# A change to a kernel

A Trainium2 kernel in raw Bass. Each change is traced through the code before it is run; then its result is given, and at the end why.

## The inputs

From the reference program:

~~~python
kernel_name = 'mk_sandwich_d1_jaxref_r8_130b8c'
~~~

The reference program's inputs, by name, type and shape:

~~~text
L0_attn_x: float32 [16, 512, 128]
L0_attn_Wq: float32 [128, 128]
L0_attn_bq: float32 [128]
L0_attn_Wk: float32 [128, 128]
L0_attn_bk: float32 [128]
L0_attn_Wv: float32 [128, 128]
L0_attn_bv: float32 [128]
L0_attn_Wp: float32 [128, 128]
L0_attn_bp: float32 [128]
L0_ffn_gate_w: float32 [128, 16]
L0_ffn_gate_b: float32 [16]
L0_ffn_w1: float32 [16, 128, 176]
L0_ffn_b1: float32 [16, 176]
L0_ffn_w3: float32 [16, 128, 176]
L0_ffn_b3: float32 [16, 176]
L0_ffn_w2: float32 [16, 176, 128]
L0_ffn_b2: float32 [16, 128]
L0_ffn_sw1: float32 [128, 352]
L0_ffn_sb1: float32 [352]
L0_ffn_sw3: float32 [128, 352]
L0_ffn_sb3: float32 [352]
L0_ffn_sw2: float32 [352, 128]
L0_ffn_sb2: float32 [128]
~~~

## The kernel

This version passes the check below. Parts that the changes do not touch are left out, as marked.

~~~python
from contextlib import ExitStack
import numpy as np
import concourse.bass as bass
from concourse import mybir
F32 = mybir.dt.float32
BF16 = mybir.dt.bfloat16
U32 = mybir.dt.uint32
I32 = mybir.dt.int32
ALU = mybir.AluOpType
ACT = mybir.ActivationFunctionType
AX = mybir.AxisListType
P = 128
NT = 4
NH, HS = 16, 8
HG = 4
NG = NH // HG
NPART = 3
ROWS = NPART * NPART * HS
SROWS = ROWS + NPART
# ... lines 20 to 24 left out
def free_ap(ap, dims, offset=0):
    return bass.AP(ap.tensor, ap.offset + offset, [list(ap.ap[0])] + [list(d) for d in dims])
class Steps:
    def __init__(self, sem, per):
        self.sem, self.per, self.k, self.base = sem, per, 0, 0
# ... lines 30 to 38 left out
def wait(eng, sem, value):
    if isinstance(value, int) and value <= 0:
        return
    eng.wait_ge(sem, value)
# ... lines 43 to 45 left out
P1_N = len(P1_UNITS) * NG
P2_N = len(P2_UNITS)
LN_STEPS = 2 * NT
C_STEPS = NT * TOPK + LN_STEPS + NT
Z_STEPS = LN_STEPS + NT - 1
SLOTS = [
    "s0 last_v s1 X V last_heads s2 s3 late_p Q cos mask0 Y v0 s4 W s5 s6 late_p sin0 s7 sin1 late_p mask1 s8 "
    "s9 mask2 mask3 late_p v1 s10 zstats zrstd M1 v2",
    "s0 s1 sin2 mask0 p s2 s3 p v3 mask1 s4 s5 sin3 p s6 mask2 v0 s7 mask3 Z p s8 p s9 heads stats s10 v1 v2",
    "s0 p p s1 s2 p residual s3 s4 p R mask0 rstats s5 s6 v3 p p s7 s8 heads mask1 v0 s9 p p v1 rrstd s10 M0 "
    "p mask2 rnormal T mask3 v2",
    "s0 s1 v3 p normal s2 s3 rX s4 p rstd mask0 s5 p mask1 third0 s6 third1 choose s7 v0 rL second p mask2 s8 "
# ... lines 58 to 64 stand in the diff
MISC_STEPS = ("heads", "M")
class Step:
    def __init__(self, what, offset, group, n, unit):
        self.what, self.offset, self.group, self.n, self.unit = what, offset, group, n, unit
def schedule():
    steps, passed, units = [], 0, 0
    for slot, text in enumerate(SLOTS):
        for word in text.split():
            what = word.rstrip("0123456789")
            offset = OFFSET[word] if word in OFFSET else OFFSET[what]
            n = int(word[len(what):] or 0)
            group = slot
            if what in ("last_v", "last_heads"):
                n, group, what = NT - 1, NG - 1, what[len("last_"):]
            elif word == "v3" or what == "heads":
                group = slot - 1
            elif what == "late_p":
                what, n, passed = "p", P1_N - LATE + passed, passed + 1
            elif what == "p":
                n, passed = passed - LATE, passed + 1
            unit = None
            if what in WIDE_STEPS:
                unit, units = units, units + 1
            steps.append(Step(what, offset, group, n, unit))
    assert passed == P1_N and units % 2 == 0
    return steps
STEPS = schedule()
WIDE_USES = [s for s in STEPS if s.unit is not None]
GATE_UNIT = next(s.unit for s in STEPS if s.what == "rL") % 2
MISC_USES = [s for s in STEPS if s.what in MISC_STEPS]
def program(nc, x, Wq, bq, Wk, bk, Wv, bv, Wp, bp, gate_w, gate_b, w1, b1, w3, b3, w2, b2,
            sw1, sb1, sw3, sb3, sw2, sb2, cos, sin, out):
    B, T, C = x.shape
# ... lines 98 to 101 left out
    TS = B * NT * TOPK
    NBLK = -(-(TS + E) // BG) * BG
    assert T == NT * P and C == P and B % 2 == 0
    EARLY = 5 * B // 8
    assert EARLY % 2 == 0 and B - EARLY <= EARLY - 3
    SCALE = 1.0 / float(np.sqrt(HS))
    ctx = ExitStack()
    with ctx:
        def sb(name, shape, dt=F32):
            return ctx.enter_context(nc.sbuf_tensor(name, shape, dt))
        def sem(name):
            return ctx.enter_context(nc.semaphore(name))
        x1 = nc.dram_tensor("x1_scratch", [B, T, C], F32, kind="Internal").ap()
        xT_d = nc.dram_tensor("transposed_scratch", [P, B, T], F32, kind="Internal").ap()
        xn_d = nc.dram_tensor("normalised_scratch", [B, T, C], F32, kind="Internal").ap()
# ... lines 117 to 122 stand in the diff
        misc = ctx.enter_context(nc.psum_tensor("misc", [P, 512], F32))
        ident = sb("ident", [P, P])
        identb = sb("identb", [P, P], BF16)
        maskneg = sb("maskneg", [P, P], BF16)
        cos_sb = sb("cos_sb", [P, NT, HS])
        sin_sb = sb("sin_sb", [P, NT, HS])
        wqkv = sb("wqkv", [P, 3 * P])
        wp = sb("wp", [P, P])
# ... lines 131 to 133 left out
        xt = sb("xt", [P, NT, P])
        xr = sb("xr", [P, NT, P])
        st = sb("st", [P, NT, 6])
        mv = sb("mv", [P, NT, 2])
        rstd = sb("rstd", [P, NT])
        vareps = sb("vareps", [P, NT])
        vareps2 = sb("vareps2", [P, NT])
        vareps3 = sb("vareps3", [P, NT])
        mhalf = sb("mhalf", [P, NT])
        st2 = sb("st2", [P, NT, 6])
# ... lines 144 to 150 stand in the diff
        rot = sb("rot", [P, NT, 2, P])
        rest = sb("rest", [P, 2, T])
        parts = sb("parts", [P, 2, NPART, T], BF16)
        qk4 = sb("qk4", [P, 4, NH, T], BF16)
        q4 = [qk4[0:96, n, :, :] for n in range(2)]
        k4 = [qk4[0:96, 2 + n, :, :] for n in range(2)]
        vext = [sb(f"vext{n}", [P, NT, NH, 32]) for n in range(2)]
        mx = sb("mx", [P, NH, NT])
        mrest = sb("mrest", [NH // 2 * NT, P])
        mparts = [sb(f"mparts{n}", [NH // 2 * NT, NPART, P], BF16) for n in range(2)]
        prob = [sb(f"prob{k}", [P, HG, T - k * P]) for k in range(NT)]
        oT = sb("oT", [P, T])
        rinv = sb("rinv", [P, NT, HG])
        y = sb("y", [P, NT, P])
        yT = sb("yT", [P, T])
# ... lines 166 to 171 left out
        rows_filled = sem("rows_filled")
        x_in = sem("x_in")
        xn_step = sem("xn_step")
        xn_ready = sem("xn_ready")
        r_centred = sem("r_centred")
        x_vareps = sem("x_vareps")
        x_rstd = sem("x_rstd")
# ... lines 179 to 181 left out
        xnT_ready = sem("xnT_ready")
        v_made = sem("v_made")
        qk_made = sem("qk_made")
        v_ready = sem("v_ready")
        qk_biased = sem("qk_biased")
        rope_cos = sem("rope_cos")
        rope_sin = sem("rope_sin")
        rotated = sem("rotated")
        qk_transposed = sem("qk_transposed")
        part1_ready = sem("part1_ready")
# ... lines 192 to 198 stand in the diff
        m_step = [sem("m_step_low"), sem("m_step_high")]
        m_ready = [sem("m_ready_low"), sem("m_ready_high")]
        m_in = [sem("m_in_low"), sem("m_in_high")]
        p2_scores = sem("p2_scores")
        exp_done = sem("exp_done")
        masked = sem("masked")
        pv_done = sem("pv_done")
        heads_copied = sem("heads_copied")
        heads_transposed = sem("heads_transposed")
        rinv_ready = sem("rinv_ready")
        y_ready = sem("y_ready")
        y_transposed = sem("y_transposed")
        yT_ready = sem("yT_ready")
        projected = sem("projected")
        xr_in = sem("xr_in")
        z_biased = sem("z_biased")
        z_step = sem("z_step")
# ... lines 216 to 229 stand in the diff
                body(2 * pair + 1, 1)
            for i in range(B - 4, B + 1):
                body(i)
        def exists(i, offset):
            return not isinstance(i, int) or 0 <= i + offset < B
        def last_use(i, at, uses, every):
            back = 0
            while True:
# ... lines 238 to 244 stand in the diff
        def unit_free(eng, i, step):
            read_by = dict(V=v_ready, X=xnT_ready, Q=qk_biased, Y=yT_ready, W=z_biased, T=rest_ready,
                           rX=r_xT_ready, rL=r_biased)
            last = last_use(i, step.unit, WIDE_USES, 2)
            if last is not None and last[1].what == "p":
                eng.wait_ge(p1_max, last[0] * P1_N + last[1].n + 1)
            elif last is not None:
                eng.wait_ge(read_by[last[1].what], last[0] + 1)
        def misc_free(eng, i, step):
            last = last_use(i, MISC_USES.index(step), MISC_USES, 1)
            if last is not None and last[1].what == "heads":
                eng.wait_ge(y_ready, last[0] * NG + last[1].group + 1)
            elif last is not None:
                eng.wait_ge(m_ready[last[1].n], last[0] + 1)
        def apart(eng):
# ... lines 260 to 265 stand in the diff
                                       + " ".join("abcd"[:len(tensor.shape) - 1]) + ")") if len(tensor.shape) > 2 else tensor[:]
            if flat.dtype != dtype:
                flat = flat.bitcast(dtype)
            steps = [int(np.prod(dims[n + 1:])) for n in range(len(dims))]
            return free_ap(flat, [[a, b] for a, b in zip(steps, dims)], offset)
        w13_sb = sb("w13_sb", [P, E, 2 * INTER])
        w2_sb = sb("w2_sb", [HALF, E, 2, P])
        sw1_sb = sb("sw1_sb", [P, NCH * HALF])
# ... lines 274 to 283 left out
        before = sb("before", [P, P], BF16)
        upto = sb("upto", [E, E], BF16)
        onesb = sb("onesb", [P, P], BF16)
        bias_rows = view(qk4, BF16, [E, WIDE], (B + 2 * NCH) * T * 2)[0:NPART]
        bias_f = view(rest, F32, [WIDE])[0:E]
        bias_rest = view(rest, F32, [WIDE], WIDE)[0:E]
        bias_parts = view(parts, BF16, [NPART, WIDE])[0:E]
        xT_all = view(qk4, F32, [B, T])
# ... lines 292 to 302 left out
        earlier = view(vext[0], BF16, [TS, E])
# ... lines 304 to 319 left out
        s_aT = [[view(qk4, F32, [T], B * T + (n * NCH + c) * T)[0:HALF] for c in range(NCH)] for n in range(2)]
        s_h = [view(prob[1], F32, [T], n * T)[0:HALF] for n in range(2)]
        s_th = [view(prob[2], F32, [T], n * T)[0:HALF] for n in range(2)]
        s_s = [view(prob[0], F32, [T], n * T)[0:HALF] for n in range(2)]
# ... lines 324 to 328 left out
        e_a = [view(parts, F32, [INTER], n * INTER) for n in range(2)]
        e_aT = [view(parts, F32, [2, P], 2 * INTER + n * 2 * P)[0:HALF] for n in range(2)]
# ... lines 331 to 399 left out
        c_ready = sem("c_ready")
        c_stored = [sem("c_stored_even"), sem("c_stored_odd")]
        N_FW = 16 * 18
        NZ = NBLK // 9
        GROUPS = NBLK // BG
        assert NBLK % 9 == 0 and TS == P and GROUPS % 2 == 0
        sorted_z = sorted_d.rearrange("(z p r) c -> z p (r c)", z=9, p=P)
        sorted_g = sorted_d.rearrange("(g k p) c -> g p k c", p=P, k=BG)
# ... lines 408 to 417 stand in the diff
        def batches(eng, body):
            body(0, 0)
            body(1, 1)
            with eng.Fori(1, B // 2) as pair:
                body(2 * pair, 0)
                body(2 * pair + 1, 1)
        def shared_early(eng, body):
            body(0, 0, True)
# ... lines 426 to 444 left out
        def _(sp):
            for w, s in ((wqkv[:, 0:P], Wq), (wqkv[:, P:2 * P], Wk), (wqkv[:, 2 * P:], Wv), (wp[:], Wp)):
                sp.dma_start(w, s).then_inc(weights_in, 16)
            for n, v in enumerate((bq, bk, bv)):
                sp.dma_start(bqkv_bc[:, n * P:(n + 1) * P], row(v).to_broadcast([P, P])).then_inc(weights_in, 16)
            sp.dma_start(bp_bc[:], row(bp).to_broadcast([P, P])).then_inc(weights_in, 16)
            sp.dma_start(cos_sb[:], cos).then_inc(weights_in, 16)
            sp.dma_start(sin_sb[:], sin).then_inc(weights_in, 16)
            def maxima_in(b, e, half):
                sp.wait_ge(m_ready[half], b + 1)
# ... lines 455 to 472 stand in the diff
                    sp.dma_start(x1_v[i - 1], z[:]).then_inc(x1_out, 16)
                if exists(i, 1):
                    maxima_in(i + 1, 1 - e, 0)
                if exists(i, -1):
                    sp.wait_ge(r_normalised, i)
                    apart(sp)
                    sp.dma_start(xn_v[i - 1], z[:]).then_inc(r_stored, 16)
                    sp.wait_ge(r_xT_ready, i)
                    apart(sp)
                    sp.dma_start(xT_d[:, i - 1, :], yT[:]).then_inc(r_kept, 16)
# ... lines 483 to 498 stand in the diff
            sp.wait_ge(r_stored, 16 * B)
            sp.wait_ge(r_chosen, B)
            def dispatch(b, e):
                if not (isinstance(b, int) and b < 2):
                    sp.wait_ge(d_out[e], until(b, e, 16 * NT * TOPK))
                    apart(sp)
                sp.dma_start(d_xn[e], xn_v[b]).then_inc(d_in[e], 16)
            dispatch(0, 0)
# ... lines 507 to 511 left out
            def block_in(g, e):
                if not (isinstance(g, int) and g < 2):
                    sp.wait_ge(e_transposed, BG * (g - 1))
                    apart(sp)
                sp.dma_start(e_x[e], sorted_g[g]).then_inc(e_in[e], 16)
            def block_out(g, e):
                sp.wait_ge(e_ready, BG * (g + 1))
                apart(sp)
# ... lines 520 to 533 left out
            def combine_in(b, e):
                if not (isinstance(b, int) and b < 2):
                    sp.wait_ge(c_stored[e], until(b, e, 16))
                    apart(sp)
                sp.dma_start(c_x[e], x1_v[b]).then_inc(c_in[e], 16)
                sp.wait_ge(s_stored[e], through(b, e, 16))
                apart(sp)
                sp.dma_start(c_z[e], shared_v[b]).then_inc(c_in[e], 16)
            def combine_out(b, e):
                sp.wait_ge(c_ready, b + 1)
                apart(sp)
# ... lines 545 to 562 left out
        def _(pool):
# ... lines 564 to 580 left out
                                    pattern=[[1, E]], channel_multiplier=-1).then_inc(ident_ready, 1)
            def inverse_deviation(out_, var, added, before, done, sums=vareps):
                apart(pool)
                nc.gpsimd.tensor_scalar(sums[:, 0:out_.shape[1]], var, EPS, None, ALU.add).then_inc(added, 1)
                pool.wait_ge(added, before + 1)
                nc.gpsimd.tensor_tensor(out_, sums[:, 0:out_.shape[1]], mhalf[:, 0:out_.shape[1]],
                                        ALU.pow).then_inc(done, 1)
            def normalised(src, mv_, rstd_, dst, centred, done, b):
                nc.gpsimd.tensor_tensor(dst[:], src[:], free_ap(mv_[:, 0, :], [[2, NT], [0, P]]), ALU.subtract).then_inc(centred, 1)
# ... lines 590 to 596 stand in the diff
                        pool.wait_ge(rows_filled, n + 1)
                for step in STEPS:
                    if not exists(i, step.offset):
                        continue
                    b, n = i + step.offset, step.n
                    if step.what == "rstd":
                        pool.wait_ge(xn_step, (b + 1) * LN_STEPS)
                        inverse_deviation(rstd[:], mv[:].rearrange("p t s -> p (t s)")[:, 1:2 * NT:2], x_vareps, b, x_rstd)
                    elif step.what == "zrstd":
# ... lines 606 to 616 left out
                    elif step.what == "mask":
                        pool.wait_ge(exp_done, b * P2_N * NG + P2_N * step.group + (4, 8, 10, 11)[n])
                        apart(pool)
# ... lines 620 to 622 left out
                    elif step.what == "sin":
                        if n == 0:
                            pool.wait_ge(qk_biased, b + 1)
                            wait(pool, rotated, b)
                        nc.gpsimd.tensor_tensor(
                            free_ap(rb[:, n, :], [[HS, 2 * NH], [2, HS // 2], [1, 2]]),
                            free_ap(qk[:, n, :], [[HS, 2 * NH], [2, HS // 2], [-1, 2]], 1),
                            free_ap(sin_sb[:, n, :], [[0, 2 * NH], [2, HS // 2], [1, 2]]),
                            ALU.mult).then_inc(rope_sin, 1)
                    elif step.what == "R":
                        pool.wait_ge(rope_cos, b + 1)
                        pool.wait_ge(rope_sin, NT * (b + 1))
                        wait(pool, qk_transposed, b)
                        heads_first = [[P, 2 * NT], [HS, NH], [1, HS]]
                        nc.gpsimd.tensor_tensor(free_ap(rot[:, 0, 0, :], [[P, 2 * NT], [1, NH], [NH, HS]]),
# ... lines 638 to 643 left out
                    elif step.what == "third":
                        pool.wait_ge(part2_ready, b + 1)
                        nc.gpsimd.tensor_tensor(parts[:, n, 2, :], rest[:, n, :], parts[:, n, 1, :],
                                                ALU.subtract).then_inc(part3_ready, 1)
# ... lines 648 to 653 left out
            def places_of(b, e, done):
                if not (isinstance(b, int) and b < 2):
                    pool.wait_ge((d_out, c_gathered)[done][e], until(b, e, 16 * NT * TOPK))
                elif done:
                    both(pool, d_out, B, 16 * NT * TOPK)
                apart(pool)
                nc.gpsimd.tensor_copy(places[e][:], place[:].rearrange("p (b n) -> p b n", b=B)[:, b, :]).then_inc(places_ready, 1)
            def dispatch(b, e):
                places_of(b, e, 0)
                pool.wait_ge(places_ready, b + 1)
                pool.wait_ge(d_in[e], through(b, e, 16))
                apart(pool)
                for n in range(NT * TOPK):
                    nc.gpsimd.indirect_dma_start(
                        out=sorted_d[:, :], out_offset=bass.IndirectOffsetOnAxis(ap=places[e][:, n:n + 1], axis=0),
# ... lines 669 to 671 left out
            def gather(b, e):
                places_of(b, e, 1)
                pool.wait_ge(places_ready, B + b + 1)
                apart(pool)
                if not (isinstance(b, int) and b < 2):
                    pool.wait_ge(c_step, (b - 2) * C_STEPS + NT * TOPK)
                    apart(pool)
                for n in range(NT * TOPK):
                    nc.gpsimd.indirect_dma_start(
                        out=c_y[e][:, n, :], out_offset=None, in_=expert_d[:, :],
                        in_offset=bass.IndirectOffsetOnAxis(ap=places[e][:, n:n + 1], axis=0)).then_inc(c_gathered[e], 16)
# ... lines 683 to 699 left out
        def _(act):
            act.wait_ge(x_in, 16)
# ... lines 702 to 710 left out
            for c in range(NCH):
                for col, v in ((sb1_col, sb1), (sb3_col, sb3)):
                    act.dma_start(col[:, c:c + 1], v[c * HALF:(c + 1) * HALF].rearrange("(h o) -> h o", o=1)).then_inc(f_fw, 16)
            act.wait_ge(zero_ready, 1)
            def clear(n):
                act.dma_start(sorted_z[n], free_ap(zeros[:], [[0, NZ], [1, P]])).then_inc(zeroed, 16)
            def body(i, parity=None):
                for step in STEPS:
# ... lines 719 to 724 stand in the diff
                        u = g * P2_N + n
                        N = T - kb * P
                        act.wait_ge(p2_scores, b * P2_N * NG + u + 1)
                        wait(act, pv_done, (b * NG + g - 1) * NT + kb + 1)
                        nc.scalar.activation(free_ap(prob[kb][:, hs_[0], :], [[1, N * len(hs_)]]),
                                             score[u % 2][:, 0:N * len(hs_)],
                                             ACT.Exp, scale=SCALE).then_inc(exp_done, 1)
                    elif step.what == "v" and n == NT - 1:
                        act.wait_ge(pv_done, (b * NG + g + 1) * NT)
                        wait(act, heads_transposed, b * NG + g)
                        nc.scalar.activation(oT[:], heads_ps[:], ACT.Copy).then_inc(heads_copied, 1)
                        if isinstance(b, int) and b < 2:
                            clear(b * NG + g)
                            if b * NG + g == 6:
                                clear(7)
                                clear(8)
                    elif step.what == "Y":
                        act.wait_ge(y_transposed, b + 1)
                        wait(act, r_kept, 16 * b)
                        nc.scalar.activation(yT[:], unit[:, 0, :], ACT.Copy).then_inc(yT_ready, 1)
                    elif step.what == "rX":
                        act.wait_ge(r_transposed, b + 1)
                        nc.scalar.activation(yT[:], unit[:, 0, :], ACT.Copy).then_inc(r_xT_ready, 1)
                    elif step.what == "rexp":
                        act.wait_ge(r_shifted, b + 1)
# ... lines 750 to 761 stand in the diff
                        nc.scalar.activation(parts[:, :, 1, :], rest[:], ACT.Copy).then_inc(part2_ready, 1)
            iterations(act, body)
            act.wait_ge(x1_ready, B)
            act.dma_start(bias_f[:, 0:INTER], b1).then_inc(bias_in, 16)
            act.dma_start(bias_f[:, INTER:2 * INTER], b3).then_inc(bias_in, 16)
            act.dma_start(bias_f[:, 2 * INTER:], b2).then_inc(bias_in, 16)
            def shared_away(b, e):
                act.wait_ge(s_ready, b + 1)
                apart(act)
# ... lines 771 to 773 left out
            def shared(b, e, first):
                for c in range(NCH):
                    n = b * NCH + c
                    act.wait_ge(s_up, n + 1)
                    if not (isinstance(n, int) and n < 2):
# ... lines 779 to 787 left out
            for r in range(NPART):
                act.dma_start(bias_rows[r:r + 1, :, :], bias_parts[:, r, :]).then_inc(bias_in, 16)
            def x_back(n, k):
                act.wait_ge(e_transposed, n + 1)
                if not (isinstance(n, int) and n < 2):
                    act.wait_ge(e_up, n - 1)
                nc.scalar.activation(e_xT[k % 2][:], (heads_ps, misc)[k % 2][:, 0:P], ACT.Copy).then_inc(e_xT_ready, 1)
            def a_back(n, k):
                act.wait_ge(e_across, n + 1)
                if not (isinstance(n, int) and n < 2):
                    act.wait_ge(e_down, n - 1)
                nc.scalar.activation(e_aT[k % 2][:], score[k % 2][0:HALF, 0:2 * P].rearrange("p (a b) -> p a b", a=2),
                                     ACT.Copy).then_inc(e_aT_ready, 1)
            def experts(g, e, last):
                for k in range(BG):
# ... lines 803 to 806 left out
                    if not (isinstance(n, int) and n < 2):
                        act.wait_ge(e_silu, n - 1)
                    nc.scalar.activation(e_th[k % 2][:], wide[k % 2][:, 0, 0:INTER], ACT.Tanh, scale=0.5).then_inc(e_tanh, 1)
                    if not (isinstance(n, int) and n < 1):
# ... lines 811 to 817 left out
        def _(dve):
# ... lines 819 to 822 left out
            for n in range(2):
                nc.vector.memset(vext[n][:, :, :, HS:HS + 1], 1.0).then_inc(filled, 1)
# ... lines 825 to 829 left out
            def normalised_heads(i, g):
                dve.wait_ge(heads_transposed, i * NG + g + 1)
                hv = misc[:].rearrange("p (t h d) -> p t h d", t=NT, h=HG)
                if g == 0:
                    wait(dve, y_transposed, i)
                nc.vector.reciprocal(rinv[:].rearrange("p t (h o) -> p t h o", o=1), hv[:, :, :, HS:HS + 1]).then_inc(rinv_ready, 1)
                dve.wait_ge(rinv_ready, i * NG + g + 1)
                nc.vector.tensor_tensor(free_ap(y[:, 0, :], [[P, NT], [HS, HG], [1, HS]], g * HG * HS),
                                        hv[:, :, :, 0:HS],
                                        free_ap(rinv[:, 0, :], [[HG, NT], [1, HG], [0, HS]]),
                                        ALU.mult).then_inc(y_ready, 1)
            def statistics(steps, src, st_, mv_):
# ... lines 842 to 844 left out
                apart(dve)
# ... lines 846 to 860 left out
            def shifted_logits(b, unit):
                dve.wait_ge(r_logits, b + 1)
                gs.round(b)
                nc.vector.tensor_tensor(lg[:], unit[:, 0, 0:NT * E].rearrange("p (t e) -> p t e", t=NT),
                                             over_tiles(gb_bc[:], 0, [[1, E]]), ALU.add).then_inc(r_biased, 1)
                dve.wait_ge(r_biased, b + 1)
                link(nc.vector.tensor_reduce(lmax[:], lg[:], axis=AX.X, op=ALU.max))
                nc.vector.tensor_tensor(lg[:], lg[:], over_tiles(lmax[:], 1, [[0, E]]), ALU.subtract).then_inc(r_shifted, 1)
            def choose(b):
                dve.wait_ge(r_exp, b + 1)
                link(nc.vector.tensor_reduce(esum[:], ex[:], axis=AX.X, op=ALU.add))
                link(nc.vector.reciprocal(esum[:], esum[:]))
                link(nc.vector.tensor_tensor(scores[:], ex[:], over_tiles(esum[:], 1, [[0, E]]), ALU.mult))
                apart(dve)
# ... lines 875 to 877 left out
                apart(dve)
# ... lines 879 to 889 left out
            def body(i, parity=None):
                for step in STEPS:
                    if not exists(i, step.offset):
                        continue
                    b, g, n = i + step.offset, step.group, step.n
                    e = par(i, parity) if step.offset % 2 == 0 else 1 - par(i, parity)
                    unit = wide[step.unit % 2] if step.unit is not None else None
# ... lines 897 to 901 left out
                    elif step.what == "choose":
                        if isinstance(b, int) and b == 0:
# ... lines 904 to 909 left out
                    elif step.what == "stats":
                        ln1.round(b)
                        dve.wait_ge(x_in, 16 * (b + 1))
                        statistics(ln1, xt, st, mv)
                        ln1.closed()
                    elif step.what == "normal":
                        wait(dve, x_transposed, b)
                        normalised(xt, mv, rstd, xn, (x_rstd, b + 1),
                                   lambda t, ins: ins.then_inc(xn_ready, 1) if t == NT - 1 else None)
                    elif step.what == "V":
                        dve.wait_ge(v_made, b + 1)
                        wait(dve, pv_done, (b - 1) * NG * NT)
                        nc.vector.tensor_tensor(
                            free_ap(vext[e][:, 0, 0, :], [[NH * 32, NT], [32, NH], [1, HS]]),
                            free_ap(unit[:, 0, :], [[P, NT], [HS, NH], [1, HS]]),
                            free_ap(bqkv_bc[:], [[0, NT], [HS, NH], [1, HS]], 2 * P), ALU.add).then_inc(v_ready, 1)
                    elif step.what == "Q":
                        dve.wait_ge(qk_made, b + 1)
                        wait(dve, rope_sin, NT * b)
                        nc.vector.tensor_tensor(qk[:], unit[:].rearrange("p a (t c) -> p (a t) c", c=2 * P),
                                                free_ap(bqkv_bc[:], [[0, NT], [1, 2 * P]]), ALU.add).then_inc(qk_biased, 1)
                    elif step.what == "cos":
                        dve.wait_ge(qk_biased, b + 1)
                        wait(dve, rotated, b)
                        nc.vector.tensor_tensor(free_ap(ra[:, 0, :], [[2 * P, NT], [HS, 2 * NH], [1, HS]]),
                                                free_ap(qk[:, 0, :], [[2 * P, NT], [HS, 2 * NH], [1, HS]]),
                                                free_ap(cos_sb[:, 0, :], [[HS, NT], [0, 2 * NH], [1, HS]]),
                                                ALU.mult).then_inc(rope_cos, 1)
                    elif step.what == "T":
                        dve.wait_ge(part1_ready, b + 1)
                        wait(dve, part3_ready, 2 * b)
                        nc.vector.tensor_tensor(rest[:], unit[:], parts[:, :, 0, :], ALU.subtract).then_inc(rest_ready, 1)
                    elif step.what == "p":
                        j, hs_ = P1_UNITS[n % len(P1_UNITS)]
                        dve.wait_ge(p1_scores, b * P1_N + n + 1)
                        if n % (P1_N // 2) == 0:
                            wait(dve, max_transposed[n // (P1_N // 2)], b)
                        L = (j + 1) * P
                        src = unit[:, :, 0:L] if j >= 2 else free_ap(unit[:, 0, :], [[L, HG], [1, L]])
                        h0 = n // len(P1_UNITS) * HG + hs_[0]
                        nc.vector.tensor_reduce(mx[:, h0:h0 + len(hs_), j:j + 1], src, axis=AX.X,
                                                op=ALU.max).then_inc(p1_max, 1)
                    elif step.what == "M":
                        ms[n].round(b)
                        dve.wait_ge(max_transposed[n], b + 1)
                        wait(dve, m_in[n], 16 * NPART * b)
                        mt, mp = misc[0:NH // 2 * NT, 0:P], mparts[n]
# ... lines 957 to 967 left out
                    elif step.what == "W":
                        zs.round(b)
                        dve.wait_ge(projected, b + 1)
                        wait(dve, r_stored, 16 * b)
                        nc.vector.tensor_tensor(z[:], unit[:, 0, :].rearrange("p (t c) -> p t c", t=NT),
# ... lines 973 to 1004 left out
            half = TS // 2
            dve.wait_ge(p_past, 1)
            for n in range(2):
                last = nc.vector.tensor_tensor(place_e[:, n * half:(n + 1) * half, :],
                                               wide[n][:].rearrange("p a (t e) -> p (a t) e", e=E),
                                               free_ap(first_place[:], [[0, half], [1, E]]), ALU.add)
# ... lines 1011 to 1014 left out
            nc.vector.tensor_reduce(place_f[:], place_e, axis=AX.X, op=ALU.add).then_inc(p_done, 1)
# ... lines 1016 to 1019 left out
            def shared_chunk(b, e, c, first):
# ... lines 1021 to 1023 left out
                if not (isinstance(n, int) and n < 2):
# ... lines 1025 to 1028 left out
                if c == 0 and not (isinstance(b, int) and b < 2):
# ... lines 1030 to 1037 left out
            def shared_out(b, e):
                dve.wait_ge(s_down, b + 1)
                if not (isinstance(b, int) and b < 2):
                    dve.wait_ge(s_stored[e], until(b, e, 16))
# ... lines 1042 to 1054 left out
            def expert_out(n, k, g, e):
                dve.wait_ge(e_down, n + 1)
                if k == 0 and not (isinstance(g, int) and g < 2):
                    dve.wait_ge(e_stored[e], until(g, e, 16))
                nc.vector.tensor_copy(e_y[e][:, k, :], wide[k % 2][:, 1, 0:P]).then_inc(e_ready, 1)
            def experts(g, e, last):
                for k in range(BG):
# ... lines 1062 to 1066 left out
                    if not (isinstance(n, int) and n < 2):
# ... lines 1068 to 1073 left out
                    elif not (isinstance(g, int) and g < 1):
# ... lines 1075 to 1079 left out
            def combine(b, e, half_batch):
                cs.round(b)
                if not (isinstance(b, int) and b < 2):
                    dve.wait_ge(c_step, (b - 2) * C_STEPS + NT * TOPK)
                nc.vector.tensor_copy(c_w[e][:], chosen_w[:].rearrange("p (b n) -> p b n", b=B)[:, b, :]).then_inc(c_weights, 1)
                dve.wait_ge(c_gathered[e], through(b, e, 16 * NT * TOPK))
                dve.wait_ge(c_in[e], through(b, e, 32))
# ... lines 1087 to 1115 left out
        def _(pe):
# ... lines 1117 to 1119 left out
            def body(i, parity=None):
                for step in STEPS:
                    if not exists(i, step.offset):
                        continue
                    b, g, n = i + step.offset, step.group, step.n
                    e = par(i, parity) if step.offset % 2 == 0 else 1 - par(i, parity)
                    if step.unit is not None:
                        unit = wide[step.unit % 2]
                        unit_free(pe, i, step)
                    if step.what == "s":
                        kb, hs_ = P2_UNITS[n]
                        u = g * P2_N + n
                        N = T - kb * P
                        if n == 0 and g % (NG // 2) == 0:
                            pe.wait_ge(m_in[g // (NG // 2)], 16 * NPART * (b + 1))
                        wait(pe, exp_done, b * P2_N * NG + u - 1)
                        for k, h4 in enumerate(hs_):
                            h = g * HG + h4
                            last = nc.tensor.matmul(score[u % 2][:, k * N:(k + 1) * N],
                                                    k4[e][0:SROWS, h, kb * P:(kb + 1) * P], q4[e][0:SROWS, h, kb * P:T],
                                                    start=True, stop=True)
                        last.then_inc(p2_scores, 1)
                    elif step.what == "v":
                        pe.wait_ge(masked, (b * NG + g) * NT + n + 1)
                        if n == 0:
                            wait(pe, heads_copied, b * NG + g)
                            pe.wait_ge(v_ready, b + 1)
                        for h4 in range(HG):
                            last = nc.tensor.matmul(heads_ps[32 * h4:32 * h4 + 32, n * P:T],
# ... lines 1149 to 1151 left out
                    elif step.what == "heads":
                        pe.wait_ge(heads_copied, b * NG + g + 1)
                        misc_free(pe, i, step)
                        for t in range(NT):
                            last = nc.tensor.transpose(misc[:, t * P:(t + 1) * P], oT[:, t * P:(t + 1) * P], ident[:])
                        last.then_inc(heads_transposed, 1)
                    elif step.what == "M":
                        misc_free(pe, i, step)
                        pe.wait_ge(p1_max, b * P1_N + (n + 1) * P1_N // 2)
                        apart(pe)
                        nc.tensor.transpose(misc[0:NH // 2 * NT, 0:P],
# ... lines 1163 to 1170 stand in the diff
                            h = n // len(P1_UNITS) * HG + h4
                            at = k * L
                            o = unit[:, k, 0:L] if j >= 2 else unit[:, at // 512, at % 512:at % 512 + L]
                            nc.tensor.matmul(o, q4[e][0:ROWS, h, j * P:(j + 1) * P], k4[e][0:ROWS, h, 0:L],
                                             start=True, stop=False)
                            last = nc.tensor.matmul(o[:, j * P:L], identb[:], maskneg[:], start=False, stop=True)
                        last.then_inc(p1_scores, 1)
                    elif step.what == "rX":
                        pe.wait_ge(r_normalised, b + 1)
                        for t in range(NT):
                            last = nc.tensor.transpose(unit[:, 0, t * P:(t + 1) * P], z[:, t, :], ident[:])
                        last.then_inc(r_transposed, 1)
                    elif step.what == "rL":
                        pe.wait_ge(r_xT_ready, b + 1)
                        if isinstance(b, int) and b == 0:
                            pe.wait_ge(f_fw, N_FW)
                        for t in range(NT):
                            last = nc.tensor.matmul(unit[:, 0, t * E:(t + 1) * E], yT[:, t * P:(t + 1) * P], gw_sb[:],
                                                    start=True, stop=True)
                        last.then_inc(r_logits, 1)
                    elif step.what == "X":
                        pe.wait_ge(xn_ready, b + 1)
                        for t in range(NT):
                            last = nc.tensor.transpose(unit[:, 0, t * P:(t + 1) * P], xn[:, t, :], ident[:])
                        last.then_inc(x_transposed, 1)
# ... lines 1196 to 1209 stand in the diff
                        for s in range(2):
                            for t in range(NT):
                                last = nc.tensor.transpose(unit[:, s, t * P:(t + 1) * P], rot[:, t, s, :], ident[:])
                        last.then_inc(qk_transposed, 1)
                    elif step.what == "Y":
                        pe.wait_ge(y_ready, (b + 1) * NG)
                        for t in range(NT):
                            last = nc.tensor.transpose(unit[:, 0, t * P:(t + 1) * P], y[:, t, :], ident[:])
                        last.then_inc(y_transposed, 1)
                    elif step.what == "W":
                        pe.wait_ge(yT_ready, b + 1)
                        for t in range(NT):
                            last = nc.tensor.matmul(unit[:, 0, t * P:(t + 1) * P], yT[:, t * P:(t + 1) * P], wp[:],
# ... lines 1223 to 1246 left out
            def shared(b, e, first):
                for c in range(NCH):
                    n = b * NCH + c
                    if not (isinstance(n, int) and n < 2):
# ... lines 1251 to 1257 left out
            def shared_down(b, e):
                pe.wait_ge(s_gated, NCH * (b + 1))
                if not (isinstance(b, int) and b < 2):
# ... lines 1261 to 1270 left out
            def experts_of(g, groups_=1):
                _, values = nc.values_load_multi_w_load_instructions(
                    blk_expert[0:1, bass.ds(g * BG, groups_ * BG)], engines=(mybir.EngineType.PE,), min_val=0, max_val=E - 1,
                    skip_runtime_bounds_check_because="a minimum bounds them where they are made")
                return list(values)
            def x_across(n, k, g, e):
                if k == 0:
                    pe.wait_ge(e_in[e], through(g, e, 16))
                if not (isinstance(n, int) and n < 2):
                    pe.wait_ge(e_xT_ready, n - 1)
                nc.tensor.transpose((heads_ps, misc)[k % 2][:, 0:P], e_x[e][:, k, :], ident[:]).then_inc(e_transposed, 1)
            def a_across(n, k):
                pe.wait_ge(e_gated, n + 1)
                if not (isinstance(n, int) and n < 2):
                    pe.wait_ge(e_aT_ready, n - 1)
                for half in range(2):
                    last = nc.tensor.transpose(score[k % 2][0:HALF, half * P:(half + 1) * P],
                                               e_a[k % 2][:, half * HALF:(half + 1) * HALF], ident[:])
                last.then_inc(e_across, 1)
            def down(n, k, expert):
                pe.wait_ge(e_aT_ready, n + 1)
                if not (isinstance(n, int) and n < 2):
                    pe.wait_ge(e_ready, n - 1)
                o = wide[k % 2][:, 1, 0:P]
                for half in range(2):
                    nc.tensor.matmul(o, e_aT[k % 2][:, half, :], w2_sb[:, expert, half, :], start=(half == 0), stop=False)
                nc.tensor.matmul(o, onesb[0:NPART, :], bias_rows[:, expert, 2 * INTER:], start=False, stop=True).then_inc(e_down, 1)
            def experts(g, e, last, of, preload):
                for k in range(BG):
# ... lines 1300 to 1305 left out
                    if not (isinstance(n, int) and n < 2):
# ... lines 1307 to 1309 left out
                    nc.tensor.matmul(o, onesb[0:NPART, :], bias_rows[:, of[BG + k], 0:2 * INTER], start=False, stop=True).then_inc(e_up, 1)
                    if k == BG - 2 and preload:
                        following = experts_of(g + 1)
                    if not (isinstance(n, int) and n < 1):
                        a_across(n - 1, k + 1)
                    if not (isinstance(n, int) and n < 2):
                        down(n - 2, k, of[BG + k - 2])
                return of[BG:] + following if preload else of[BG:]
            def round_of_groups(g, last):
                of = [None] * BG + experts_of(g) if isinstance(g, int) and g == 0 else experts_of(g - 1, 2)
# ... lines 1320 to 1336 left out
def rope_tables(length, dim):
    inv = (np.float32(1.0) / np.float32(10000.0) ** (np.arange(dim // 2, dtype=np.float32) * np.float32(2.0) / np.float32(dim))).astype(np.float32)
    ang = np.arange(length, dtype=np.float32)[:, None] * inv[None, :]
    c = np.repeat(np.cos(ang), 2, axis=1)
    s = np.repeat(np.sin(ang), 2, axis=1) * np.tile(np.array([-1.0, 1.0], np.float32), dim // 2)
    lay = lambda a: np.ascontiguousarray(a.astype(np.float32).reshape(length // P, P, dim).transpose(1, 0, 2))
    return lay(c), lay(s)
def kernel(**inputs):
# ... lines 1345 to 1350 left out
    arrays["cos"], arrays["sin"] = rope_tables(arrays["attn_x"].shape[1], HS)
    for name, a in arrays.items():
        args.append(nc.dram_tensor(name, a.shape, mybir.dt.from_np(a.dtype), kind="ExternalInput").ap())
    out = nc.dram_tensor("out", arrays["attn_x"].shape, F32, kind="ExternalOutput").ap()
# ... lines 1355 to 1357 left out
~~~

## The check

Each version is built for the chip and then run in the instruction-level simulator with its race detector on. The run must end, and the outputs must be finite and agree with the reference within bounds. A version can fail by a data race, a semaphore race, a deadlock, NaN or inf, wrong values, a read of memory that it has not written, or a refusal by the build. The simulator fills memory that was never written with NaN and refuses most reads of bytes that still belong to an earlier tile. The race detector takes semaphore waits and drains, with what follows from them, as order. Queue order serves between TensorE's matmuls and transposes, except in the row-tile case below; on another engine it does not order a compute instruction's write after an earlier compute instruction's read, whatever the distance. It also counts as data races, when nothing orders them, two engines on one PSUM bank and 32-partition quadrant, reads included; two matmuls from different row tiles of one tiling mode into one bank and quadrant; and two Pool instructions in which different Q7 cores both read or both write the same 16 partitions, the cores being counted from each operand's start partition. A wait on an engine's compute instruction covers its earlier compute instructions. Most reads of SBUF or PSUM bytes last written under another tensor's name are refused, padding included.

## Change 1, to the kernel above

~~~diff
--- before.py
+++ after.py
@@ -58,7 +58,7 @@
     "heads mask3 p s9 p chosen rexp s10 v1 v2",
 ]
 LATE = " ".join(SLOTS).split().count("late_p")
-OFFSET = dict(stats=3, rstd=3, normal=3, X=2, Q=2, cos=2, sin=2, R=2, T=2, second=2, third=2, V=1, p=1, late_p=0, M0=1, M1=0,
+OFFSET = dict(stats=4, rstd=4, normal=4, X=3, Q=3, cos=3, sin=3, R=3, T=3, second=3, third=3, V=1, p=1, late_p=0, M0=1, M1=0,
               s=0, v=0, mask=0, heads=0, last_v=-1, last_heads=-1, Y=-1, W=-1, zstats=-1, zrstd=-1, Z=-1, residual=-1,
               rstats=-1, rrstd=-1, rnormal=-1, rX=-1, rL=-1, choose=-1, rexp=-1, chosen=-1)
 WIDE_STEPS = ("V", "X", "Q", "Y", "W", "T", "p", "rX", "rL")
@@ -117,6 +117,7 @@
         shared_d = nc.dram_tensor("shared_scratch", [B, T, C], F32, kind="Internal").ap()
         sorted_d = nc.dram_tensor("sorted_scratch", [NBLK * P, C], F32, kind="Internal").ap()
         expert_d = nc.dram_tensor("expert_scratch", [NBLK * P, C], F32, kind="Internal").ap()
+        parts_d = [nc.dram_tensor(f"parts_scratch{n}", [2, NPART, P, T], BF16, kind="Internal").ap() for n in range(2)]
         wide = [ctx.enter_context(nc.psum_tensor(f"wide{n}", [P, 2, 512], F32)) for n in range(2)]
         score = [ctx.enter_context(nc.psum_tensor(f"score{n}", [P, 512], F32)) for n in range(2)]
         heads_ps = ctx.enter_context(nc.psum_tensor("heads_ps", [P, 512], F32))
@@ -144,7 +145,7 @@
         mv2 = sb("mv2", [P, NT, 2])
         rstd2 = sb("rstd2", [P, NT])
         xn = sb("xn", [P, NT, P])
-        xnT = sb("xnT", [P, NT * P])
+        xnT = [sb(f"xnT{n}", [P, NT * P]) for n in range(2)]
         qk = sb("qk", [P, NT, 2 * P])
         ra = sb("ra", [P, NT, 2 * P])
         rb = sb("rb", [P, NT, 2 * P])
@@ -192,7 +193,8 @@
         rest_ready = sem("rest_ready")
         part2_ready = sem("part2_ready")
         part3_ready = sem("part3_ready")
-        shuffled = sem("shuffled")
+        parts_out = sem("parts_out")
+        shuffled = [[sem("shuffled_even_low"), sem("shuffled_even_high")], [sem("shuffled_odd_low"), sem("shuffled_odd_high")]]
         p1_scores = sem("p1_scores")
         p1_max = sem("p1_max")
         max_transposed = [sem("max_transposed_low"), sem("max_transposed_high")]
@@ -216,14 +218,14 @@
         z_ready = sem("z_ready")
         x1_ready = sem("x1_ready")
         x1_out = sem("x1_out")
-        N_SHUFFLE = 2 * NPART * NPART * 16
+        N_SHUFFLE = 2 * NPART * 16
         N_W = 10 * 16
         x_v = x.rearrange("b (t p) c -> b p t c", p=P)
         x1_v = x1.rearrange("b (t p) c -> b p t c", p=P)
         out_v = out.rearrange("b (t p) c -> b p t c", p=P)
         row = lambda a: a.rearrange("(o n) -> o n", o=1)
         def iterations(eng, body):
-            for i in (-3, -2, -1, 0, 1):
+            for i in (-4, -3, -2, -1, 0, 1):
                 body(i)
             with eng.Fori(1, B // 2 - 2) as pair:
                 body(2 * pair, 0)
@@ -238,7 +240,7 @@
                 at -= every
                 if at < 0:
                     at, back = at + len(uses), back + 1
-                if isinstance(i, int) and i - back < -3:
+                if isinstance(i, int) and i - back < -4:
                     return None
                 if not isinstance(i, int) or 0 <= i - back + uses[at].offset < B:
                     return i + uses[at].offset - back, uses[at]
@@ -260,6 +262,10 @@
             eng.sem_inc(waits_passed, 1)
         def par(i, parity):
             return i % 2 if parity is None else parity
+        def through(b, e, unit):
+            return (unit // 2) * (b - e) + unit
+        def until(b, e, unit):
+            return (unit // 2) * (b - e)
         block = ctx.enter_context(nc.Block())
         def view(tensor, dtype, dims, offset=0):
             flat = tensor[:].rearrange("p " + " ".join("abcd"[:len(tensor.shape) - 1]) + " -> p ("
@@ -408,10 +414,6 @@
         expert_g = expert_d.rearrange("(g k p) c -> g p k c", p=P, k=BG)
         xn_v = xn_d.rearrange("b (t p) c -> b p t c", p=P)
         shared_v = shared_d.rearrange("b (t p) c -> b p t c", p=P)
-        def through(b, e, unit):
-            return (unit // 2) * (b - e) + unit
-        def until(b, e, unit):
-            return (unit // 2) * (b - e)
         def both(eng, sems, rounds, unit):
             for s in sems:
                 eng.wait_ge(s, rounds // 2 * unit)
@@ -455,18 +457,38 @@
                 for r in range(NPART):
                     sp.dma_start(q4[e][ROWS + r:ROWS + r + 1, half * NH // 2:(half + 1) * NH // 2, :],
                                  mparts[half][:, r, :]).then_inc(m_in[half], 16)
+            def shuffle(b, e, half):
+                hs_ = slice(half * NH // 2, (half + 1) * NH // 2)
+                at = half * NH // 2 * T
+                for a in range(NPART):
+                    rows = slice(a * NPART * HS, (a + 1) * NPART * HS)
+                    q_a = parts_d[e][0, a]
+                    sp.dma_start(q4[e][rows, hs_, :],
+                                 bass.AP(q_a.tensor, q_a.offset + at, [[NH * T, HS], [0, NPART], [1, NH // 2 * T]])
+                                 ).then_inc(shuffled[e][half], 16)
+                    k_all = parts_d[e][1, 0]
+                    sp.dma_start(k4[e][rows, hs_, :],
+                                 bass.AP(k_all.tensor, k_all.offset + at, [[NH * T, HS], [P * T, NPART], [1, NH // 2 * T]])
+                                 ).then_inc(shuffled[e][half], 16)
             def body(i, parity=None):
                 e = par(i, parity)
                 if exists(i, -1):
                     wait(sp, x1_ready, i - 1)
                     apart(sp)
                     sp.dma_start(xr[:], x_v[i - 1]).then_inc(xr_in, 16)
-                if exists(i, 3):
-                    wait(sp, xn_ready, i + 3)
+                if exists(i, 4):
+                    wait(sp, xn_ready, i + 4)
                     apart(sp)
-                    sp.dma_start(xt[:], x_v[i + 3]).then_inc(x_in, 16)
+                    sp.dma_start(xt[:], x_v[i + 4]).then_inc(x_in, 16)
                 if exists(i, 0):
                     maxima_in(i, e, 1)
+                if exists(i, 2):
+                    wait(sp, p2_scores, i * P2_N * NG + P2_N * NG // 2)
+                    apart(sp)
+                    if isinstance(i, int) and i < 0:
+                        sp.wait_ge(rows_filled, 2)
+                    sp.wait_ge(parts_out, 16 * (i + 3))
+                    shuffle(i + 2, e, 0)
                 if exists(i, -1):
                     sp.wait_ge(x1_ready, i)
                     apart(sp)
@@ -483,16 +505,16 @@
                 if exists(i, 2):
                     wait(sp, p2_scores, (i + 1) * P2_N * NG)
                     apart(sp)
-                    if isinstance(i, int) and i < 0:
-                        sp.wait_ge(rows_filled, 2)
-                    sp.wait_ge(part1_ready, i + 3)
+                    shuffle(i + 2, e, 1)
+                if exists(i, 3):
+                    sp.wait_ge(part1_ready, i + 4)
                     apart(sp)
-                    sp.wait_ge(part3_ready, 2 * (i + 3))
-                    for a in range(NPART):
-                        for b in range(NPART):
-                            r = (a * NPART + b) * HS
-                            sp.dma_start(q4[e][r:r + HS, :, :], parts[:, 0, a, :]).then_inc(shuffled, 16)
-                            sp.dma_start(k4[e][r:r + HS, :, :], parts[:, 1, b, :]).then_inc(shuffled, 16)
+                    sp.wait_ge(part3_ready, 2 * (i + 4))
+                    if not isinstance(i, int) or i >= -1:
+                        for half in range(2):
+                            sp.wait_ge(shuffled[1 - e][half], through(i + 1, 1 - e, N_SHUFFLE))
+                    sp.dma_start(parts_d[1 - e].rearrange("s a p t -> p (s a) t"),
+                                 parts[:].rearrange("p s a t -> p (s a) t")).then_inc(parts_out, 16)
             iterations(sp, body)
             sp.wait_ge(r_kept, 16 * B)
             sp.dma_start(xT_all, xT_d).then_inc(r_back, 16)
@@ -590,7 +612,7 @@
                 pool.wait_ge(centred, b + 1)
                 nc.gpsimd.tensor_tensor(dst[:], dst[:], free_ap(rstd_[:], [[1, NT], [0, P]]), ALU.mult).then_inc(done, 1)
             def body(i, parity=None):
-                if isinstance(i, int) and i == -2:
+                if isinstance(i, int) and i == -3:
                     pool.wait_ge(x_rstd, 1)
                     for n in range(2):
                         nc.gpsimd.memset(k4[n][64:96, :, :], 1.0).then_inc(rows_filled, 1)
@@ -719,6 +741,7 @@
                     if not exists(i, step.offset):
                         continue
                     b, g, n = i + step.offset, step.group, step.n
+                    e = par(i, parity) if step.offset % 2 == 0 else 1 - par(i, parity)
                     unit = wide[step.unit % 2] if step.unit is not None else None
                     if step.what == "s":
                         kb, hs_ = P2_UNITS[n]
@@ -750,12 +773,12 @@
                         nc.scalar.activation(ex[:], lg[:], ACT.Exp).then_inc(r_exp, 1)
                     elif step.what == "X":
                         act.wait_ge(x_transposed, b + 1)
-                        wait(act, v_made, b)
+                        wait(act, v_made, b - 1)
                         wait(act, qk_made, b)
-                        nc.scalar.activation(xnT[:], unit[:, 0, :], ACT.Copy).then_inc(xnT_ready, 1)
+                        nc.scalar.activation(xnT[e][:], unit[:, 0, :], ACT.Copy).then_inc(xnT_ready, 1)
                     elif step.what == "T":
                         act.wait_ge(qk_transposed, b + 1)
-                        wait(act, shuffled, b * N_SHUFFLE)
+                        wait(act, parts_out, 16 * b)
                         nc.scalar.activation(parts[:, :, 0, :], unit[:], ACT.Copy).then_inc(part1_ready, 1)
                     elif step.what == "second":
                         act.wait_ge(rest_ready, b + 1)
@@ -1163,8 +1186,8 @@
                                             mx[:, n * NH // 2:(n + 1) * NH // 2, :].rearrange("p h t -> p (h t)"),
                                             ident[:]).then_inc(max_transposed[n], 1)
                     elif step.what == "p":
-                        if n == 0:
-                            pe.wait_ge(shuffled, (b + 1) * N_SHUFFLE)
+                        if n % (P1_N // 2) == 0:
+                            pe.wait_ge(shuffled[e][n // (P1_N // 2)], through(b, e, N_SHUFFLE))
                         j, hs_ = P1_UNITS[n % len(P1_UNITS)]
                         L = (j + 1) * P
                         for k, h4 in enumerate(hs_):
@@ -1196,14 +1219,14 @@
                     elif step.what == "V":
                         pe.wait_ge(xnT_ready, b + 1)
                         for t in range(NT):
-                            last = nc.tensor.matmul(unit[:, 0, t * P:(t + 1) * P], xnT[:, t * P:(t + 1) * P],
+                            last = nc.tensor.matmul(unit[:, 0, t * P:(t + 1) * P], xnT[e][:, t * P:(t + 1) * P],
                                                     wqkv[:, 2 * P:], start=True, stop=True)
                         last.then_inc(v_made, 1)
                     elif step.what == "Q":
                         pe.wait_ge(xnT_ready, b + 1)
                         for t in range(NT):
                             last = nc.tensor.matmul(unit[:, t // 2, t % 2 * 2 * P:(t % 2 + 1) * 2 * P],
-                                                    xnT[:, t * P:(t + 1) * P], wqkv[:, 0:2 * P], start=True, stop=True)
+                                                    xnT[e][:, t * P:(t + 1) * P], wqkv[:, 0:2 * P], start=True, stop=True)
                         last.then_inc(qk_made, 1)
                     elif step.what == "T":
                         pe.wait_ge(rotated, b + 1)
~~~

### Trace

1. The diff in order.
- `OFFSET`: stats through third move one batch earlier; V, p, s and the rest stay.
- `parts_d`: two bf16 DRAM scratches [2, 3, 128, 512].
- `xnT`: two buffers.
- Semaphores: `parts_out` is new, `shuffled` becomes [parity][half].
- `N_SHUFFLE` = 96; iterations start at -4; `last_use` floor is -4.
- `through`/`until` move up.
- SP: new `shuffle`, x load at offset 4, half shuffles at offset 2, a parts store at offset 3.
- Pool: rows fill at i == -3.
- ACT: `e`, xnT[e], v_made b-1, parts_out.
- PE: p waits per half; V and Q read xnT[e].

2. Loop bounds. B is even; `Fori(1, B // 2 - 2)` ends at pair B/2-3, so symbolic i runs from 2 to B-5. The largest offset, 4, gives batch B-1, in range. The tail from B-4 tests `exists`. At i=-4 only stats, rstd and normal of batch 0 run, and SP loads x0 in that iteration. `last_use` at symbolic i=2 looks back to i=1, where offset -1 is batch 0. Bounds hold.

3. The xn chain. At i, SP waits xn_ready i+4, so normal of batch i+3 (previous iteration) has read xt before x[i+4] lands. Normal for b=i+4 waits x_transposed b, given by X of batch i+3 in slot 0. This group keeps its mutual distances.

4. xnT: does X overwrite what V needs? At i, X handles i+3 and V handles i+1: same parity, and X precedes V in slot 0. ACT waits `v_made, b - 1` = i+2, so V(i+1) is finished before the copy. PE issues V after its X transpose, and V waits only for xnT_ready i+2, given two iterations ago, and for its own wide unit. X and V have neighbouring, different units, so V does not wait for X's copy. There is no cycle. Q has offset 3 and e = 1-par, the buffer X has just filled; V's e is the same. In the ramp, b=0 and 1, the `v_made` waits are at most 0, skipped over fresh buffers.

5. The parts store. SP at i waits part1_ready i+4 and part3_ready 2(i+4). Pool's third follows part2_ready, so all three planes are covered. The destination is parts_d[1-e], the parity of i+3. Its earlier readers are the shuffles of batch i+1: `through(i + 1, 1 - e, 96)`. For i=-1: e=1, through(0,0)=96. For i=0: through(1,1)=96. For i=1: through(2,0)=192. Each half issues 3 × 2 DMAs × 16 = 96. Counts agree.

6. Parts reuse. ACT T of b waits parts_out 16b, so store b-1 has read parts. Second comes later on ACT, and Pool third waits part2_ready, which follows. DVE's `rest` keeps its part3_ready wait. Closed.

7. Shuffle layout. parts partition p is d·16+h (`heads_first` with NH, HS). DRAM offset p·T + t = d·NH·T + h·T + t. The q source [[NH*T, 8],[0,3],[1,4096]] makes rows a·24 + d·3 + b from q part a. The k source with P*T makes the same rows from k part b. All nine part pairs meet for every d, so the sum over 72 rows is only permuted. The start `at` = half·8·512 picks heads 0-7 or 8-15. Both sides have 24·4096 elements. The old copy also paired differently shaped operands ([8,16,512] with [128,512]). The destination takes partitions from dim 0 only; the repetition is in the source, which the Trainium skill's DMA page permits. Every run is 8 KiB.

8. When are q4/k4 free? Half 0 for batch i+2 waits p2_scores 44i+22 (P2_N 11, NG 4): groups 0 and 1, heads 0-7. Late_p of batch i reads upper heads and stands in slot 0, earlier in PE order. Half 1 waits 44(i+1). The maxima DMAs write rows 72-74 while the shuffle writes 0-71. Rows 64-95 of k4 are memset at i=-3; the first shuffle at i=-2 waits rows_filled 2. Half 1 follows on the same SP queue.

9. Do the p reads match? SLOTS hold 4 late and 5+9+6 others, P1_N = 24. n=0 waits half 0 and n=12 waits half 1; heads are n//6·4, so 0-11 use heads 0-7. Late n=20-23 follow the n=12 wait of the previous iteration. e is the parity of i+1, and through(b,e,96) equals that batch's full count.

10. Semaphore order. The next increment of shuffled[e][0] needs p2 scores of batch i, which PE issues after both p waits of i; SP waits itself before reissuing. Store b increments parts_out after part1_ready b+1, past ACT's wait for 16b. SP's wait 16(i+3) precedes the next store in its program. At each wait only the counted DMAs can have been issued, so the mixed-completion hazard of the Trainium skill's DMA page is absent.

11. Cycles? SP at i half 0 needs p2 groups 0 and 1, whose low maxima were sent at i-1 and whose inputs are older. Between the halves SP needs x1_ready, m_ready low (M0 after 13 p's, 12 needed), r_normalised and r_xT_ready, all of this iteration. T in slot 2 needs store i+2, at SP's end of i-1, which needs only work of i-1. Within the iteration PE waits on SP's later part through `rnormal`, which needs SP's x1 store before rX in slot 3; the group 0 and 1 scores that half 0 needs stand before rX in PE's order. No cycle appears.

12. Space and names. xnT adds 2 KiB per partition and there are four more semaphores; totals cannot be formed. Any view of xnT in a later omitted line cannot be judged. `apart` is partly left out; the new runs of consecutive waits resemble the old rows_filled and part1_ready pair.

13. Weighing. No fault follows from the printed lines. The riskiest access is the early half-0 overwrite of q4/k4, closed by the p2_scores wait at 44i+22 and the head split; next is the xnT copy, closed by v_made b-1. The forecast is a pass.

Verdict before the run: it passes the check (chance of passing: 85 in 100).

### Result

The version passed the check. It also gave the right result on a Trainium2 chip.

## Why change 1 passed

A near version failed with a data race:

~~~text
RaceCondition: Serialization hazard (Pool instruction with Q7 core 4 writing SBUF partitions 64-79 then Pool instruction with Q7 core 0 writing SBUF partitions 64-79): the earlier instruction is Pool instruction #30 and engine Pool is only synchronized with Pool instructions through #27 when the current instruction issues; two Q7 cores both reading, or both writing, the same 16 SBUF partitions at the same time can corrupt data and hang the Pool engine (seen on trn2 hardware). Make the Pool engine wait for the earlier instruction's completion before it issues the current one.
Earlier instruction:
[cut]
~~~

From that version to this one:

~~~diff
--- before.py
+++ after.py
@@ -613,5 +613,5 @@
                 nc.gpsimd.tensor_tensor(dst[:], dst[:], free_ap(rstd_[:], [[1, NT], [0, P]]), ALU.mult).then_inc(done, 1)
             def body(i, parity=None):
-                if isinstance(i, int) and i == -2:
+                if isinstance(i, int) and i == -3:
                     pool.wait_ge(x_rstd, 1)
                     for n in range(2):
~~~

It could most easily break at Pool's `memset(k4[n][64:96, :, :], 1.0)`. The check states the rule and the message confirms it: Q7 cores are counted from each operand's start partition, and two cores writing the same 16 partitions need a completion wait or an explicit drain between the two instructions. Core 0 of the memset writes partitions 64-79; in a 128-partition Pool instruction core 4 writes them.

With `rstd=4`, body(-4) gives Pool only batch 0's rstd. Its last instruction is the `pow` that raises `x_rstd` to 1. The guard `i == -3` puts the memset directly after it, so `pool.wait_ge(x_rstd, 1)` covers all earlier Pool work. `pool.wait_ge(rows_filled, n + 1)` then closes each memset.

The near version kept `i == -2`. Body(-3) had by then run batch 0's sin, R and third and batch 1's rstd, yet the wait still asked for 1. In its slot, rstd precedes third0 and third1. Pool waits for `added` before the `pow`, then issues `pow`, third0 and third1. That fits the message: synchronised through #27, with #30 likely third1 and the current instruction the first memset. The names behind the ids are inferred. In the kernel before the change, offset 3 with `i == -2` kept the same distance.

The trace in hindsight. The forecast was right. One remark is false: step 12 calls `apart` partly left out, but its whole body, `eng.sem_inc(waits_passed, 1)`, stands in the diff directly before `def par(i, parity):`. Nothing in the forecast rested on it. Steps 4 to 10 decided it: they close the xnT reuse, the scratch reuse and the early overwrite of q4/k4, and their counts (96, 192, 22, 44, 24) recount correctly.

The trace missed the risk shown by the near run. Step 8 notes "Rows 64-95 of k4 are memset at i=-3" and tests only that the fill precedes the shuffle; it never asks which Pool instructions `x_rstd` covers. Step 13 ranks the half-0 overwrite as riskiest.

Step 12 rested on left-out lines for space and views of xnT; the pass settles that the build fits and that no such view fails the check. The pass also bears out step 11's finding of no cycle.

To carry over. When a pipeline stage is moved an iteration earlier, recheck each guard tied to a fixed iteration: list the Pool instructions issued before a partition-offset Pool operand and confirm that its semaphore value covers the last one.
